# Choice of PSUM score bank from which ScalarE and VectorE read the projected queries in the attention stage

A Trainium2 kernel in raw Bass, reviewed for correctness before it was run.

## The reference

~~~python
import numpy as np
import jax
import jax.numpy as jnp
def _softmax(x, axis=-1):
    return jax.nn.softmax(x, axis=axis)
def _gelu(x):
    return jax.nn.gelu(x, approximate=True)
def _silu(x):
    return jax.nn.silu(x)
def _sigmoid(x):
    return jax.nn.sigmoid(x)
def _layernorm(x, axis=-1, eps=1e-05):
    m = jnp.mean(x, axis=axis, keepdims=True)
    v = jnp.var(x, axis=axis, keepdims=True)
    return (x - m) / jnp.sqrt(v + eps)
def _scatter_add(tgt, idx, src, axis=0):
    return tgt.at[idx].add(src)
def _segment_sum(src, seg, n):
    return jax.ops.segment_sum(src, seg, n)
kernel_name = 'mk_seq_postln_d1_jaxref_r8_bd2d6f'
def setup_inputs(seed: int=0):
    np.random.seed(seed)
    _w = jnp.asarray
    def _L0_attn_setup():
        import jax, jax.numpy as jnp
        import numpy as np
        import math
        B, S, H, M, NH = (4, 128, 128, 4096, 1)
        def _reference_tuple_inner(hidden_states, Wq, bq, Wk, bk, Wv, bv, Wo, bo, memory_keys, memory_values, memory_age):
            b, s, _ = hidden_states.shape
            q = (hidden_states @ Wq.T + bq).reshape(b, s, NH, -1)
            k = (hidden_states @ Wk.T + bk).reshape(b, s, NH, -1)
            v = (hidden_states @ Wv.T + bv).reshape(b, s, NH, -1)
            scores = jnp.einsum('bshd,hmd->bshm', q, memory_keys) / math.sqrt(H)
            probs = jax.nn.softmax(scores, axis=-1)
            mem_out = jnp.einsum('bshm,hmd->bshd', probs, memory_values)
            age = memory_age + 1.0
            importance = probs.sum(axis=(0, 1))
            _, upd_idx = jax.lax.top_k(age + (1.0 - importance), s)
            h_idx = jnp.arange(NH)[:, None]
            src_k = k[0, -1][:, None, :]
            src_v = v[0, -1][:, None, :]
            new_keys = memory_keys.at[h_idx, upd_idx].set(src_k)
            new_values = memory_values.at[h_idx, upd_idx].set(src_v)
            new_age = age.at[h_idx, upd_idx].set(0.0)
            output = mem_out.reshape(b, s, -1) @ Wo.T + bo
            access_counts = jnp.sum(probs > 0.01, axis=(0, 1))
            max_scores = jnp.max(scores, axis=-1).mean()
            memory_usage = jnp.mean((new_age > 0).astype(jnp.float32))
            return (output, access_counts, max_scores, memory_usage, new_keys, new_values, new_age)
        key = jax.random.key(seed)
        ks = jax.random.split(key, 12)
        init = lambda k, shape: jax.random.normal(k, shape, dtype=jnp.float32) * 0.02
        return {'hidden_states': jax.random.normal(ks[0], (B, S, H), dtype=jnp.float32), 'Wq': init(ks[1], (H, H)), 'bq': jnp.zeros((H,), jnp.float32), 'Wk': init(ks[2], (H, H)), 'bk': jnp.zeros((H,), jnp.float32), 'Wv': init(ks[3], (H, H)), 'bv': jnp.zeros((H,), jnp.float32), 'Wo': init(ks[4], (H, H)), 'bo': jnp.zeros((H,), jnp.float32), 'memory_keys': init(ks[5], (NH, M, H)), 'memory_values': init(ks[6], (NH, M, H)), 'memory_age': jnp.zeros((NH, M), jnp.float32)}
    _L0_attn_in = _L0_attn_setup()
    def _L0_ffn_setup():
        import jax, jax.numpy as jnp
        import numpy as np
        D_IN, D_HID = (128, 512)
        def _ternary(key, shape):
            return jax.random.randint(key, shape, -1, 2).astype(jnp.float32)
        def _tlin(x, w, s):
            return jnp.einsum('bsi,oi->bso', x, w) * s
        key = jax.random.key(seed)
        ks = jax.random.split(key, 12)
        inv = lambda fan: 1.0 / np.sqrt(fan).astype(np.float32)
        return {'x': jax.random.normal(ks[0], (4, 256, D_IN), dtype=jnp.float32), 'w1_w': _ternary(ks[1], (D_HID, D_IN)), 'w1_s': jax.random.uniform(ks[2], (D_HID,), dtype=jnp.float32) * inv(D_IN), 'w2_w': _ternary(ks[3], (D_HID, D_IN)), 'w2_s': jax.random.uniform(ks[4], (D_HID,), dtype=jnp.float32) * inv(D_IN), 'h1_w': _ternary(ks[5], (D_HID, D_HID)), 'h1_s': jax.random.uniform(ks[6], (D_HID,), dtype=jnp.float32) * inv(D_HID), 'h2_w': _ternary(ks[7], (D_HID, D_HID)), 'h2_s': jax.random.uniform(ks[8], (D_HID,), dtype=jnp.float32) * inv(D_HID), 'w3_w': _ternary(ks[9], (D_IN, D_HID)), 'w3_s': jax.random.uniform(ks[10], (D_IN,), dtype=jnp.float32) * inv(D_HID)}
    _L0_ffn_in = _L0_ffn_setup()
    _d = {'L0_attn_hidden_states': _L0_attn_in['hidden_states'], 'L0_attn_Wq': _L0_attn_in['Wq'], 'L0_attn_bq': _L0_attn_in['bq'], 'L0_attn_Wk': _L0_attn_in['Wk'], 'L0_attn_bk': _L0_attn_in['bk'], 'L0_attn_Wv': _L0_attn_in['Wv'], 'L0_attn_bv': _L0_attn_in['bv'], 'L0_attn_Wo': _L0_attn_in['Wo'], 'L0_attn_bo': _L0_attn_in['bo'], 'L0_attn_memory_keys': _L0_attn_in['memory_keys'], 'L0_attn_memory_values': _L0_attn_in['memory_values'], 'L0_attn_memory_age': _L0_attn_in['memory_age'], 'L0_ffn_w1_w': _L0_ffn_in['w1_w'], 'L0_ffn_w1_s': _L0_ffn_in['w1_s'], 'L0_ffn_w2_w': _L0_ffn_in['w2_w'], 'L0_ffn_w2_s': _L0_ffn_in['w2_s'], 'L0_ffn_h1_w': _L0_ffn_in['h1_w'], 'L0_ffn_h1_s': _L0_ffn_in['h1_s'], 'L0_ffn_h2_w': _L0_ffn_in['h2_w'], 'L0_ffn_h2_s': _L0_ffn_in['h2_s'], 'L0_ffn_w3_w': _L0_ffn_in['w3_w'], 'L0_ffn_w3_s': _L0_ffn_in['w3_s']}
    _x0 = _d['L0_attn_hidden_states']
    _d['L0_attn_hidden_states'] = jax.random.normal(jax.random.fold_in(jax.random.key(seed), 1), (32, 256, 128), dtype=_x0.dtype)
    del _x0
    return _d
def reference(L0_attn_hidden_states, L0_attn_Wq, L0_attn_bq, L0_attn_Wk, L0_attn_bk, L0_attn_Wv, L0_attn_bv, L0_attn_Wo, L0_attn_bo, L0_attn_memory_keys, L0_attn_memory_values, L0_attn_memory_age, L0_ffn_w1_w, L0_ffn_w1_s, L0_ffn_w2_w, L0_ffn_w2_s, L0_ffn_h1_w, L0_ffn_h1_s, L0_ffn_h2_w, L0_ffn_h2_s, L0_ffn_w3_w, L0_ffn_w3_s):
    def _L0_attn_ref(hidden_states, Wq, bq, Wk, bk, Wv, bv, Wo, bo, memory_keys, memory_values, memory_age):
        import jax, jax.numpy as jnp
        import numpy as np
        import math
        B, S, H, M, NH = (4, 128, 128, 4096, 1)
        def _reference_tuple_inner(hidden_states, Wq, bq, Wk, bk, Wv, bv, Wo, bo, memory_keys, memory_values, memory_age):
            b, s, _ = hidden_states.shape
            q = (hidden_states @ Wq.T + bq).reshape(b, s, NH, -1)
            k = (hidden_states @ Wk.T + bk).reshape(b, s, NH, -1)
            v = (hidden_states @ Wv.T + bv).reshape(b, s, NH, -1)
            scores = jnp.einsum('bshd,hmd->bshm', q, memory_keys) / math.sqrt(H)
            probs = jax.nn.softmax(scores, axis=-1)
            mem_out = jnp.einsum('bshm,hmd->bshd', probs, memory_values)
            age = memory_age + 1.0
            importance = probs.sum(axis=(0, 1))
            _, upd_idx = jax.lax.top_k(age + (1.0 - importance), s)
            h_idx = jnp.arange(NH)[:, None]
            src_k = k[0, -1][:, None, :]
            src_v = v[0, -1][:, None, :]
            new_keys = memory_keys.at[h_idx, upd_idx].set(src_k)
            new_values = memory_values.at[h_idx, upd_idx].set(src_v)
            new_age = age.at[h_idx, upd_idx].set(0.0)
            output = mem_out.reshape(b, s, -1) @ Wo.T + bo
            access_counts = jnp.sum(probs > 0.01, axis=(0, 1))
            max_scores = jnp.max(scores, axis=-1).mean()
            memory_usage = jnp.mean((new_age > 0).astype(jnp.float32))
            return (output, access_counts, max_scores, memory_usage, new_keys, new_values, new_age)
        return _reference_tuple_inner(hidden_states, Wq, bq, Wk, bk, Wv, bv, Wo, bo, memory_keys, memory_values, memory_age)[0]
    def _L0_ffn_ref(x, w1_w, w1_s, w2_w, w2_s, h1_w, h1_s, h2_w, h2_s, w3_w, w3_s):
        import jax, jax.numpy as jnp
        import numpy as np
        D_IN, D_HID = (128, 512)
        def _ternary(key, shape):
            return jax.random.randint(key, shape, -1, 2).astype(jnp.float32)
        def _tlin(x, w, s):
            return jnp.einsum('bsi,oi->bso', x, w) * s
        h = jax.nn.silu(_tlin(x, w1_w, w1_s)) * _tlin(x, w2_w, w2_s)
        h = jax.nn.gelu(_tlin(h, h1_w, h1_s), approximate=False)
        h = jax.nn.gelu(_tlin(h, h2_w, h2_s), approximate=False)
        return _tlin(h, w3_w, w3_s)
    x = L0_attn_hidden_states
    x = _layernorm(x + _L0_attn_ref(x, L0_attn_Wq, L0_attn_bq, L0_attn_Wk, L0_attn_bk, L0_attn_Wv, L0_attn_bv, L0_attn_Wo, L0_attn_bo, L0_attn_memory_keys, L0_attn_memory_values, L0_attn_memory_age), axis=-1)
    x = _layernorm(x + _L0_ffn_ref(x, L0_ffn_w1_w, L0_ffn_w1_s, L0_ffn_w2_w, L0_ffn_w2_s, L0_ffn_h1_w, L0_ffn_h1_s, L0_ffn_h2_w, L0_ffn_h2_s, L0_ffn_w3_w, L0_ffn_w3_s), axis=-1)
    return x
_drawn_inputs = setup_inputs
def setup_inputs(seed=0):
    import zlib
    import numpy as np
    out = dict(_drawn_inputs(seed))
    spreads = {'L0_attn_bq': (0.0, 2.0),
     'L0_attn_bk': (0.0, 0.1),
     'L0_attn_bv': (0.0, 0.1),
     'L0_attn_bo': (0.0, 0.79),
     'L0_attn_memory_age': (0.0, 0.1)}
    factors = {'L0_attn_Wq': 64.0,
     'L0_attn_Wo': 64.0,
     'L0_attn_memory_keys': 64.0,
     'L0_attn_memory_values': 60.707,
     'L0_ffn_w1_w': 8.0,
     'L0_ffn_w1_s': 8.0,
     'L0_ffn_w2_w': 8.0,
     'L0_ffn_w2_s': 8.0,
     'L0_ffn_h1_w': 8.0,
     'L0_ffn_h1_s': 8.0,
     'L0_ffn_h2_w': 8.0,
     'L0_ffn_h2_s': 8.0,
     'L0_ffn_w3_w': 8.0,
     'L0_ffn_w3_s': 8.0}
    for name, (base, spread) in spreads.items():
        noise = np.random.default_rng([zlib.crc32(name.encode()), seed]).standard_normal(out[name].shape)
        drawn = base * np.exp(spread * noise) if base else spread * noise
        out[name] = jnp.asarray(drawn.astype(out[name].dtype))
    for name, factor in factors.items():
        out[name] = (out[name] * factor).astype(out[name].dtype)
    return out
~~~

## The kernel before

This version failed with a data race:

~~~text
PsumBankConflict: PSUM bank conflict (core 0): Activation READ(s_ps) and the earlier DVE READ(s_ps) both use PSUM bank 2, partitions 0-31, and nothing orders them: the earlier instruction is DVE instruction #9 and engine Activation is only synchronized with DVE instructions through #8. Two engines may not access one 2048-byte PSUM bank within the same 32-partition quadrant at the same time, reads included and whether or not their bytes overlap (here partitions 0-127 on DVE and 0-127 on Activation): the bank is one single-ported RAM per partition and the hardware does not arbitrate. On trn2 the NEFF runs to completion and NRT reports TRAINIUM_NC_ERROR_TYPE_PSUM_COLLISION (NRT_EXEC_COMPLETED_WITH_ERR, code 1004), a colliding read can return corrupted data and a colliding Activation or DVE write is mostly dropped; measured for every pairing of a PE write, an Activation read or write and a DVE read or write in one block, clean across quadrants and across banks. Order the two with a semaphore wait, or put them on different banks. (neuron-cc's scheduler fences such pairs, in a pass concourse does not run; Tile serializes the accesses to each PSUM bank.)
[cut]
~~~

~~~python
from contextlib import ExitStack
import numpy as np
import concourse.bass as bass
from concourse import mybir
FP32 = mybir.dt.float32
FP32R = mybir.dt.float32r
FP16 = mybir.dt.float16
ALU = mybir.AluOpType
ACT = mybir.ActivationFunctionType
AX = mybir.AxisListType
P = 128
TOKENS = 32 * 256
SLOTS = 4096
HID = 512
SCALE = float(P) ** -0.5
LIFT = 10.0
EPS = 1e-5
PAIRS = TOKENS // (2 * P)
SC = 512
STEPS = 2 * SLOTS // SC
PIECE = 1024
PIECES = SLOTS // PIECE
T_LAG = 4
PV_LAG = 6
BT = 512
BLOCKS = TOKENS // BT
HC = HID // P
W_AT, W_COLS = {}, 0
for _name, _cols in (("w1", HID), ("w2", HID), ("h1", HC * HID), ("h2", HC * HID), ("w3", HC * P)):
    W_AT[_name] = W_COLS
    W_COLS += _cols
def at_least(eng, sem, value):
    if isinstance(value, int) and value <= 0:
        return
    eng.wait_ge(sem, value)
def valid(index, end):
    return not isinstance(index, int) or 0 <= index < end
def attention(nc, xT, wqT, bq, kT, v, weights, o_dram, den, keys, w_raw, low_max):
    ctx = ExitStack()
    with ctx:
        def sb(name, shape, dt):
            return ctx.enter_context(nc.sbuf_tensor(name, shape, dt))
        def sem(name):
            return ctx.enter_context(nc.semaphore(name))
        k_hi, k_lo = keys[:, 0:SLOTS], keys[:, SLOTS:2 * SLOTS]
        v_hi = sb("v_hi", [P, SLOTS // P, P], FP32R)
        v_lo = sb("v_lo", [P, SLOTS // P, P], FP32R)
        s_buf = sb("s_buf", [P, 2, SLOTS], FP32)
        p16 = sb("p16", [P, 2, 2, 2, SLOTS], FP16)
        pT = sb("pT", [P, 4, 2, 4 * P], FP32R)
        q_buf = sb("q_buf", [P, 2, 2, 2 * P], FP32R)
        x_in = sb("x_in", [P, 2 * P], FP32)
        o_tmp = sb("o_tmp", [P, 2 * P], FP32)
        o_sum = sb("o_sum", [P, 2 * P], FP32)
        ident = sb("ident", [P, P], FP16)
        wq = sb("wq", [P, P], FP32)
        bq_col = sb("bq_col", [P, 1], FP32)
        part_max = sb("part_max", [P, 2, PIECES], FP32)
        row_max = sb("row_max", [P, 2], FP32)
        bias = sb("bias", [P, 2], FP32)
        low_parts = sb("low_parts", [P, 4], FP32)
        k_raw = p16[:, 0, 1, :, :].rearrange("p a n -> p (a n)").bitcast(FP32)
        v_raw = p16[:, 1, 1, :, :].rearrange("p a n -> p (a n)").bitcast(FP32)
        s_ps = ctx.enter_context(nc.psum_tensor("s_ps", [P, 2, PIECE], FP32))
        t_ps = ctx.enter_context(nc.psum_tensor("t_ps", [P, 2, 2, 4 * P], FP16))
        o_ps = ctx.enter_context(nc.psum_tensor("o_ps", [P, 2, 4 * P], FP32))
        k_loaded = [sem(f"k_loaded{n}") for n in range(PIECES)]
        v_loaded, wq_loaded, bq_loaded, w_loaded = map(sem, ("v_loaded", "wq_loaded", "bq_loaded", "w_loaded"))
        x_loaded, q_projected, q_high, q_split = map(sem, ("x_loaded", "q_projected", "q_high", "q_split"))
        ident_ready, k_high, k_split, v_high, v_split = map(sem, ("ident_ready", "k_high", "k_split", "v_high", "v_split"))
        scored, bias_ready, exped, highed, split = map(sem, ("scored", "bias_ready", "exped", "highed", "split"))
        scores_moved, row_maxed = sem("scores_moved"), sem("row_maxed")
        transposed, pT_ready, pv_done = map(sem, ("transposed", "pT_ready", "pv_done"))
        o_half, o_ready, o_stored = sem("o_half"), sem("o_ready"), sem("o_stored")
        w_high, w_low, w_maxed, low_found = map(sem, ("w_high", "w_low", "w_maxed", "low_found"))
        v_hi_flat = v_hi[:, :, :].rearrange("p c d -> p (c d)")
        v_lo_flat = v_lo[:, :, :].rearrange("p c d -> p (c d)")
        def piece(t, n):
            return t[:, n * PIECE:(n + 1) * PIECE]
        def frames(eng, frame):
            frame(0, 0)
            frame(1, 1)
            with eng.Fori(1, PAIRS // 2 - 1) as half:
                frame(half * 2, 0)
                frame(half * 2 + 1, 1)
            for f in range(PAIRS - 2, PAIRS + 2):
                frame(f, f % 2)
        def unit_bank(par, j):
            return (par + j + (j >= PIECES)) % 2
        block_ctx = ctx.enter_context(nc.Block())
        @block_ctx.sync
        def _(sp):
            def load_x(pair):
                sp.dma_start(x_in[:, :], xT[:, bass.ds(pair * 2 * P, 2 * P)]).then_inc(x_loaded, 16)
            load_x(0)
            sp.dma_start(wq[:, :], wqT).then_inc(wq_loaded, 16)
            for n in range(PIECES):
                sp.dma_start(piece(k_raw, n), piece(kT, n)).then_inc(k_loaded[n], 16)
                if n == 0:
                    sp.dma_start(bq_col[:, :], bq).then_inc(bq_loaded, 16)
            sp.wait_ge(q_projected, 1)
            load_x(1)
            sp.dma_start(v_raw.rearrange("p (c d) -> p c d", d=P), v).then_inc(v_loaded, 16)
            for name, t in weights.items():
                rows = t.shape[0] // P
                cols = rows * t.shape[1]
                sp.dma_start(w_raw[:, W_AT[name]:W_AT[name] + cols].rearrange("p (k n) -> p k n", k=rows),
                             t.rearrange("(k p) n -> p k n", p=P)).then_inc(w_loaded, 16)
            def frame(f, par):
                if valid(f + 2, PAIRS):
                    sp.wait_ge(q_projected, f + 2)
                    load_x(f + 2)
                if valid(f - 2, PAIRS):
                    sp.wait_ge(o_ready, f - 1)
                    sp.dma_start(o_dram[:, bass.ds((f - 2) * 2 * P, 2 * P)], o_sum[:, :]).then_inc(o_stored, 16)
            frames(sp, frame)
            sp.wait_ge(o_stored, 16 * PAIRS)
        @block_ctx.gpsimd
        def _(pool):
            nc.gpsimd.memset(ident[:, :], 0.0).then_inc(ident_ready, 1)
            pool.wait_ge(ident_ready, 1)
            nc.gpsimd.affine_select(out=ident[:, :], in_=ident[:, :], compare_op=ALU.not_equal, fill=1.0, base=0,
                                    pattern=[[-1, P]], channel_multiplier=1).then_inc(ident_ready, 1)
            pool.wait_ge(w_maxed, 4)
            nc.gpsimd.partition_all_reduce(low_max[:, :], low_parts[:, 3:4], P, bass.bass_isa.ReduceOp.max).then_inc(low_found, 1)
            pool.wait_ge(low_found, 1)
        @block_ctx.scalar
        def _(act):
            def q_high_part(p, par):
                act.wait_ge(q_projected, p + 1)
                at_least(act, scored, 8 * p - 8)
                nc.scalar.activation(q_buf[:, par, 0, :], s_ps[:, 1 - par if p is 0 else par, 0:2 * P], ACT.Identity,
                                     bias=bq_col[:, :]).then_inc(q_high, 1)
            act.wait_ge(bq_loaded, 16)
            q_high_part(0, 0)
            for n in range(PIECES):
                act.wait_ge(k_loaded[n], 16)
                nc.scalar.activation(piece(k_hi, n), piece(k_raw, n), ACT.Copy).then_inc(k_high, 1)
            def exp_half(p, tile, half):
                act.wait_ge(bias_ready, 2 * p + tile + 1)
                s = s_buf[:, tile, half * SLOTS // 2:(half + 1) * SLOTS // 2]
                nc.scalar.activation(s, s, ACT.Exp, bias=bias[:, tile:tile + 1], scale=SCALE,
                                     accum_out=den[:, bass.ds(4 * p + 2 * tile + half, 1)]).then_inc(exped, 1)
            def frame(f, par):
                for t in range(STEPS):
                    u = 16 * f + (t - 16 - T_LAG)
                    if valid(u, 16 * PAIRS):
                        act.wait_ge(transposed, u + 1)
                        at_least(act, pv_done, u - 3)
                        nc.scalar.activation(pT[:, t % 4, :, :], t_ps[:, t % 2, :, :], ACT.Copy).then_inc(pT_ready, 1)
                    if t == 8 and valid(f + 1, PAIRS):
                        q_high_part(f + 1, 1 - par)
                    if t in (0, 2) and valid(f - 1, PAIRS):
                        exp_half(f - 1, 1, t // 2)
                    if t in (8, 10) and valid(f, PAIRS):
                        exp_half(f, 0, (t - 8) // 2)
                    if f is 0 and t == 10:
                        act.wait_ge(v_loaded, 16)
                        nc.scalar.activation(v_hi_flat, v_raw, ACT.Copy).then_inc(v_high, 1)
                    if t == PV_LAG and valid(f - 2, PAIRS):
                        act.wait_ge(pv_done, 16 * f - 16)
                        at_least(act, o_ready, f - 2)
                        nc.scalar.activation(o_tmp[:, :], o_ps[:, par, 2 * P:], ACT.Copy).then_inc(o_half, 1)
            frames(act, frame)
        @block_ctx.vector
        def _(dve):
            def q_low_part(p, par):
                dve.wait_ge(q_high, p + 1)
                nc.vector.scalar_tensor_tensor(out=q_buf[:, par, 1, :], in0=s_ps[:, 1 - par if p is 0 else par, 0:2 * P],
                                               scalar=bq_col[:, :], in1=q_buf[:, par, 0, :].bitcast(FP32),
                                               op0=ALU.add, op1=ALU.subtract).then_inc(q_split, 1)
            q_low_part(0, 0)
            for n in range(PIECES):
                dve.wait_ge(k_high, n + 1)
                nc.vector.tensor_tensor(piece(k_lo, n), piece(k_raw, n), piece(k_hi, n).bitcast(FP32), ALU.subtract).then_inc(k_split, 1)
            def p_high(p, tile, k, par):
                dve.wait_ge(exped, 4 * p + 2 * tile + k // 2 + 1)
                if tile == 0 and k == 0:
                    at_least(dve, transposed, 16 * p - 16)
                nc.vector.tensor_copy(piece(p16[:, par, tile, 0, :], k), piece(s_buf[:, tile, :], k)).then_inc(highed, 1)
            def p_low(p, tile, k, par):
                dve.wait_ge(highed, 8 * p + 4 * tile + k + 1)
                nc.vector.tensor_tensor(piece(p16[:, par, tile, 1, :], k), piece(s_buf[:, tile, :], k),
                                        piece(p16[:, par, tile, 0, :], k), ALU.subtract).then_inc(split, 1)
            def find_low_weights():
                dve.wait_ge(w_loaded, 16 * len(weights))
                dve.wait_ge(scored, 8 * PAIRS)
                nc.vector.tensor_copy(keys[:, 0:W_COLS], w_raw[:, :]).then_inc(w_high, 1)
                dve.wait_ge(w_high, 1)
                room = 2 * SLOTS - W_COLS
                for n, at in enumerate(range(0, W_COLS, room)):
                    cols = min(room, W_COLS - at)
                    left = keys[:, W_COLS:W_COLS + cols]
                    at_least(dve, w_maxed, n)
                    nc.vector.tensor_tensor(left, w_raw[:, at:at + cols], keys[:, at:at + cols].bitcast(FP32),
                                            ALU.subtract).then_inc(w_low, 1)
                    dve.wait_ge(w_low, n + 1)
                    nc.vector.reduce_max(low_parts[:, n:n + 1], left.bitcast(FP32), AX.X, apply_absolute_value=True).then_inc(w_maxed, 1)
                dve.wait_ge(w_maxed, 3)
                nc.vector.reduce_max(low_parts[:, 3:4], low_parts[:, 0:3], AX.X).then_inc(w_maxed, 1)
            def frame(f, par):
                for j in range(2 * PIECES):
                    tile, k = divmod(j, PIECES)
                    before = (f - 1, 1, k, 1 - par) if tile == 0 else (f, 0, k, par)
                    if valid(before[0], PAIRS):
                        p_high(*before)
                    if valid(f, PAIRS):
                        dve.wait_ge(scored, 8 * f + j + 1)
                        if k == 0:
                            at_least(dve, split, 8 * f - 4 + 4 * tile)
                        nc.vector.tensor_scalar(piece(s_buf[:, tile, :], k), s_ps[:, unit_bank(par, j), :], 1.0, None,
                                                ALU.mult, ALU.max, accum_out=part_max[:, tile, k:k + 1]).then_inc(scores_moved, 1)
                        if k == PIECES - 1:
                            dve.wait_ge(scores_moved, 8 * f + j + 1)
                            nc.vector.reduce_max(row_max[:, tile:tile + 1], part_max[:, tile, :], AX.X).then_inc(row_maxed, 1)
                            dve.wait_ge(row_maxed, 2 * f + tile + 1)
                            nc.vector.tensor_scalar(bias[:, tile:tile + 1], row_max[:, tile:tile + 1], -SCALE, LIFT,
                                                    ALU.mult, ALU.add).then_inc(bias_ready, 1)
                    if j == PIECES and valid(f + 1, PAIRS):
                        q_low_part(f + 1, 1 - par)
                    if valid(before[0], PAIRS):
                        p_low(*before)
                    if f is 0 and j >= PIECES:
                        dve.wait_ge(v_high, 1)
                        nc.vector.tensor_tensor(piece(v_lo_flat, k), piece(v_raw, k), piece(v_hi_flat, k).bitcast(FP32),
                                                ALU.subtract).then_inc(v_split, 1)
                    if j == 4 and valid(f - 2, PAIRS):
                        dve.wait_ge(o_half, f - 1)
                        at_least(dve, o_stored, 16 * (f - 2))
                        nc.vector.tensor_tensor(o_sum[:, :], o_ps[:, par, 0:2 * P], o_tmp[:, :], ALU.add).then_inc(o_ready, 1)
                if f is PAIRS:
                    find_low_weights()
            frames(dve, frame)
        @block_ctx.tensor
        def _(pe):
            def q_project(p, bank):
                pe.wait_ge(x_loaded, 16 * (p + 1))
                nc.tensor.matmul(s_ps[:, bank, 0:2 * P], wq[:, :], x_in[:, :], start=True, stop=True).then_inc(q_projected, 1)
            pe.wait_ge(wq_loaded, 16)
            q_project(0, 1)
            def frame(f, par):
                if f is 0:
                    pe.wait_ge(q_split, 1)
                if f is 1:
                    pe.wait_ge(ident_ready, 2)
                for t in range(STEPS):
                    u = 16 * f + (t - 16 - T_LAG)
                    if valid(u, 16 * PAIRS):
                        p, pp, s = (f - 1, 1 - par, t - T_LAG) if t >= T_LAG else (f - 2, par, t + 16 - T_LAG)
                        if s % 4 == 0:
                            pe.wait_ge(split, 8 * p + 4 + s // 4 + 1)
                        at_least(pe, pT_ready, u - 1)
                        for c in range(2):
                            for part in range(2):
                                for tile in range(2):
                                    at = (2 * s + c) * P
                                    last = nc.tensor.transpose(
                                        t_ps[:, t % 2, c, (2 * part + tile) * P:(2 * part + tile + 1) * P],
                                        p16[:, pp, tile, part, at:at + P], ident[:, :])
                        last.then_inc(transposed, 1)
                    if valid(f, PAIRS):
                        tile, c = divmod(t, STEPS // 2)
                        j = t // 2
                        if t == STEPS // 2 and valid(f + 1, PAIRS):
                            at_least(pe, scores_moved, 8 * f + 3)
                            q_project(f + 1, par)
                        if t % 2 == 0:
                            if j == PIECES + 1 and valid(f + 1, PAIRS):
                                pe.wait_ge(q_split, f + 2)
                            elif j == PIECES + 1:
                                pe.wait_ge(scores_moved, 8 * f + 4)
                            else:
                                at_least(pe, scores_moved, 8 * f + j - 1 + (j == PIECES))
                            if f is 0 and tile == 0:
                                pe.wait_ge(k_split, j + 1)
                        out = s_ps[:, unit_bank(par, j), (t % 2) * SC:(t % 2 + 1) * SC]
                        q_h = q_buf[:, par, 0, tile * P:(tile + 1) * P]
                        q_l = q_buf[:, par, 1, tile * P:(tile + 1) * P]
                        k_h, k_l = k_hi[:, c * SC:(c + 1) * SC], k_lo[:, c * SC:(c + 1) * SC]
                        nc.tensor.matmul(out, q_h, k_h, start=True, stop=False)
                        nc.tensor.matmul(out, q_h, k_l, start=False, stop=False)
                        last = nc.tensor.matmul(out, q_l, k_h, start=False, stop=True)
                        if t % 2 == 1:
                            last.then_inc(scored, 1)
                    w = 16 * f + (t - 16 - PV_LAG)
                    if valid(w, 16 * PAIRS):
                        p, pp, s = (f - 1, 1 - par, t - PV_LAG) if t >= PV_LAG else (f - 2, par, t + 16 - PV_LAG)
                        pe.wait_ge(pT_ready, w + 1)
                        if s == 0:
                            at_least(pe, o_ready, p - 1)
                            if f is 1:
                                pe.wait_ge(v_split, PIECES)
                        for c in range(2):
                            first, final = s == 0 and c == 0, s == STEPS - 1 and c == 1
                            nc.tensor.matmul(o_ps[:, pp, :], v_hi[:, 2 * s + c, :], pT[:, (t - PV_LAG) % 4, c, :],
                                             start=first, stop=False, skip_group_check=True)
                            last = nc.tensor.matmul(o_ps[:, pp, 0:2 * P], v_lo[:, 2 * s + c, :],
                                                    pT[:, (t - PV_LAG) % 4, c, 0:2 * P],
                                                    start=False, stop=final, skip_group_check=True)
                        last.then_inc(pv_done, 1)
            frames(pe, frame)
def ffn(nc, x_rows, woT, bo, scale_cols, o_dram, den, keys, w_raw, low_max, out_rows):
    ctx = ExitStack()
    with ctx:
        def sb(name, shape, dt):
            return ctx.enter_context(nc.sbuf_tensor(name, shape, dt))
        def sem(name):
            return ctx.enter_context(nc.semaphore(name))
        w_hi = keys[:, 0:W_COLS]
        w_lo = sb("w_lo", [P, W_COLS], FP32R)
        wo_raw = sb("wo_raw", [P, P], FP32)
        wo_hi = sb("wo_hi", [P, P], FP32R)
        wo_lo = sb("wo_lo", [P, P], FP32R)
        scales = sb("scales", [P, 4 * HC + 1], FP32)
        bo_all = sb("bo_all", [P, P], FP32)
        den_sum = sb("den_sum", [P, TOKENS // P], FP32)
        rden = sb("rden", [P, TOKENS // P], FP32)
        ident = sb("ident2", [P, P], FP32)
        minus_half = sb("minus_half", [P, 4], FP32)
        eps = sb("eps", [P, 4], FP32)
        spare = sb("spare", [P, 2], FP32)
        o_in = sb("o_in", [P, 2, BT], FP32)
        x_in = sb("x_in2", [P, 2, 4, P], FP32)
        xb = sb("xb", [P, 4, P], FP32)
        o_hi = sb("o_hi", [P, BT], FP32R)
        o_lo = sb("o_lo", [P, BT], FP32R)
        z1 = sb("z1", [P, 4, P], FP32)
        x1 = sb("x1", [P, 4, P], FP32)
        stats = sb("stats", [P, 2, 4, 6], FP32)
        moments = sb("moments", [P, 2, 4, 2], FP32)
        rstd = sb("rstd", [P, 2, 4], FP32)
        var_eps = sb("var_eps", [P, 2, 4], FP32)
        x1T = sb("x1T", [P, TOKENS], FP32)
        x1_hi = sb("x1_hi", [P, BT], FP32R)
        x1_lo = sb("x1_lo", [P, BT], FP32R)
        gate = sb("gate", [P, 2, BT], FP32)
        prod = sb("prod", [P, 2, BT], FP32)
        gelu = sb("gelu", [P, 2, 2, BT], FP32)
        h_hi = sb("h_hi", [P, 3, HC, BT], FP32R)
        h_lo = sb("h_lo", [P, 3, HC, BT], FP32R)
        z2T = sb("z2T", [P, BT], FP32)
        y_out = sb("y_out", [P, 2, 4, P], FP32)
        ring = ctx.enter_context(nc.psum_tensor("ring", [P, 4, BT], FP32))
        y3_ps = ctx.enter_context(nc.psum_tensor("y3_ps", [P, BT], FP32))
        y_ps = ctx.enter_context(nc.psum_tensor("y_ps", [P, 4, P], FP32))
        x1_ps = ctx.enter_context(nc.psum_tensor("x1_ps", [P, BT], FP32))
        z2_ps = ctx.enter_context(nc.psum_tensor("z2_ps", [P, 4, P], FP32))
        wo_loaded, small_loaded = sem("wo_loaded"), sem("small_loaded")
        wo_high, wo_split, w_split, rden_ready, const_ready = map(
            sem, ("wo_high", "wo_split", "w_split", "rden_ready", "const_ready"))
        o_loaded = [sem("oo_loaded0"), sem("oo_loaded1")]
        x_loaded = [sem("xx_loaded0"), sem("xx_loaded1")]
        o_high, o_split, xb_ready, y_done = map(sem, ("o_high", "o_split", "xb_ready", "y_done"))
        z1_ready, stats1_ready, moments1_ready, var1_ready, rstd1_ready, x1_ready = map(
            sem, ("z1_ready", "stats1_ready", "moments1_ready", "var1_ready", "rstd1_ready", "x1_ready"))
        x1_transposed, x1T_ready, x1_high, x1_split = map(sem, ("x1_transposed", "x1T_ready", "x1_high", "x1_split"))
        in_done, mid1_done, mid2_done = map(sem, ("in_done", "mid1_done", "mid2_done"))
        gated, prod_ready, prod_high, in_split = map(sem, ("gated", "prod_ready", "prod_high", "in_split"))
        gelu_f = [sem("gelu_f1"), sem("gelu_f2")]
        gelu_h = [sem("gelu_h1"), sem("gelu_h2")]
        gelu_split = [sem("gelu_split1"), sem("gelu_split2")]
        y3_done, z2T_ready, z2_transposed = map(sem, ("y3_done", "z2T_ready", "z2_transposed"))
        stats2_ready, moments2_ready, var2_ready, rstd2_ready, y_ready = map(
            sem, ("stats2_ready", "moments2_ready", "var2_ready", "rstd2_ready", "y_ready"))
        waited = sem("waited")
        y_stored = [sem("y_stored0"), sem("y_stored1")]
        def weight(t, name, k, j, width=HID):
            o = W_AT[name] + k * width + j * P
            return t[:, o:o + P]
        FIRST, LAST = -2, BLOCKS
        def turns(eng, turn):
            for i in range(FIRST, 2):
                turn(i, i // 2, i % 2)
            n = (BLOCKS - 4) // 2
            with eng.Fori(1, 1 + n) as half:
                turn(half * 2, half, 0)
                turn(half * 2 + 1, half, 1)
            for i in range(2 + 2 * n, LAST + 1):
                turn(i, i // 2, i % 2)
        block_ctx = ctx.enter_context(nc.Block())
        @block_ctx.sync
        def _(sp):
            def load(b, par, b2):
                sp.dma_start(o_in[:, par, :], o_dram[:, bass.ds(b * BT, BT)]).then_inc(o_loaded[par], 16)
                sp.dma_start(x_in[:, par, :, :], x_rows[:, bass.ds(b * 4, 4), :]).then_inc(x_loaded[par], 16)
            sp.dma_start(wo_raw[:, :], woT).then_inc(wo_loaded, 16)
            load(0, 0, 0)
            load(1, 1, 0)
            for n, t in enumerate(scale_cols):
                sp.dma_start(scales[:, n * HC:n * HC + t.shape[1]], t).then_inc(small_loaded, 16)
            sp.dma_start(bo_all[:, :], bo.partition_broadcast(P)).then_inc(small_loaded, 16)
            def turn(i, i2, par):
                if valid(i - 1, BLOCKS):
                    sp.wait_ge(y_ready, 4 * i)
                    sp.dma_start(out_rows[:, bass.ds(4 * (i - 1), 4), :], y_out[:, 1 - par, :, :]).then_inc(y_stored[1 - par], 16)
                if valid(i + 2, BLOCKS) and valid(i + 4, BLOCKS):
                    sp.wait_ge(o_split, i + 3)
                    sp.wait_ge(xb_ready, i + 3)
                    load(i + 4, par, 0)
            for i in range(FIRST, 2):
                turn(i, i // 2, i % 2)
            n = (BLOCKS - 6) // 2
            with sp.Fori(1, 1 + n) as half:
                turn(half * 2, half, 0)
                turn(half * 2 + 1, half, 1)
            for i in range(2 + 2 * n, LAST + 1):
                turn(i, i // 2, i % 2)
            for par in range(2):
                sp.wait_ge(y_stored[par], 16 * BLOCKS // 2)
        @block_ctx.gpsimd
        def _(pool):
            nc.gpsimd.memset(ident[:, :], 0.0).then_inc(const_ready, 1)
            nc.gpsimd.memset(minus_half[:, :], -0.5).then_inc(const_ready, 1)
            nc.gpsimd.memset(eps[:, :], EPS).then_inc(const_ready, 1)
            pool.wait_ge(const_ready, 3)
            nc.gpsimd.affine_select(out=ident[:, :], in_=ident[:, :], compare_op=ALU.not_equal, fill=1.0, base=0,
                                    pattern=[[-1, P]], channel_multiplier=1).then_inc(const_ready, 1)
            pool.wait_ge(small_loaded, 6 * 16)
            def add_bias(b, b2, par):
                pool.wait_ge(x_loaded[par], 16 * b2 + 16)
                at_least(pool, z1_ready, 4 * b)
                nc.gpsimd.tensor_tensor(xb[:, :, :], x_in[:, par, :, :],
                                        bo_all[:, :].unsqueeze(1).broadcast_to([P, 4, P]), ALU.add).then_inc(xb_ready, 1)
            def inverse_deviation(b, which, moments_ready, var_ready, ready):
                pool.wait_ge(moments_ready, 4 * b + 4)
                nc.gpsimd.tensor_tensor(var_eps[:, which, :], moments[:, which, :, 1], eps[:, :], ALU.add).then_inc(var_ready, 1)
                pool.wait_ge(var_ready, b + 1)
                nc.gpsimd.tensor_tensor(rstd[:, which, :], var_eps[:, which, :], minus_half[:, :], ALU.pow).then_inc(ready, 1)
            def turn(i, i2, par):
                if valid(i + 2, BLOCKS):
                    add_bias(i + 2, i2 + 1, par)
                if valid(i - 1, BLOCKS):
                    inverse_deviation(i - 1, 1, moments2_ready, var2_ready, rstd2_ready)
                if valid(i + 2, BLOCKS):
                    inverse_deviation(i + 2, 0, moments1_ready, var1_ready, rstd1_ready)
            turns(pool, turn)
        @block_ctx.scalar
        def _(act):
            act.wait_ge(wo_loaded, 16)
            nc.scalar.activation(wo_hi[:, :], wo_raw[:, :], ACT.Copy).then_inc(wo_high, 1)
            act.wait_ge(small_loaded, 6 * 16)
            def o_high_part(b, b2, par):
                act.wait_ge(o_loaded[par], 16 * b2 + 16)
                at_least(act, y_done, b)
                nc.scalar.activation(o_hi[:, :], o_in[:, par, :], ACT.Copy).then_inc(o_high, 1)
            def gates(b):
                for j in range(HC + 1):
                    if j < HC:
                        act.wait_ge(in_done, 8 * b + 2 * j + 1)
                        at_least(act, prod_ready, 4 * b + j - 1)
                        nc.scalar.activation(gate[:, j % 2, :], ring[:, (2 * j) % 4, :], ACT.Silu,
                                             scale=scales[:, j:j + 1]).then_inc(gated, 1)
                    if j >= 1:
                        act.wait_ge(prod_ready, 4 * b + j)
                        if j == 1:
                            at_least(act, mid1_done, 4 * b)
                        nc.scalar.activation(h_hi[:, 0, j - 1, :], prod[:, (j - 1) % 2, :], ACT.Copy).then_inc(prod_high, 1)
            def gelus(b, layer, done, used_by):
                col = (1 + layer) * HC
                for j in range(HC):
                    act.wait_ge(done, 4 * b + j + 1)
                    at_least(act, gelu_split[layer - 1], 4 * b + j - 1)
                    nc.scalar.activation(gelu[:, layer - 1, j % 2, :], ring[:, j, :], ACT.Gelu,
                                         scale=scales[:, col + j:col + j + 1]).then_inc(gelu_f[layer - 1], 1)
                    if j == 0:
                        at_least(act, *used_by)
                    nc.scalar.activation(h_hi[:, layer, j, :], ring[:, j, :], ACT.Gelu,
                                         scale=scales[:, col + j:col + j + 1]).then_inc(gelu_h[layer - 1], 1)
            def turn(i, i2, par):
                if valid(i + 2, BLOCKS):
                    o_high_part(i + 2, i2 + 1, par)
                if valid(i + 1, BLOCKS):
                    gates(i + 1)
                if valid(i, BLOCKS):
                    gelus(i, 2, mid2_done, (y3_done, i))
                if valid(i + 2, BLOCKS):
                    act.wait_ge(x1_transposed, i + 3)
                    nc.scalar.activation(x1T[:, bass.ds((i + 2) * BT, BT)], x1_ps[:, :], ACT.Copy).then_inc(x1T_ready, 1)
                if valid(i + 1, BLOCKS):
                    gelus(i + 1, 1, mid1_done, (mid2_done, 4 * (i + 1)))
            turns(act, turn)
        @block_ctx.vector
        def _(dve):
            nc.vector.tensor_tensor(den_sum[:, :], den[:, 0::2], den[:, 1::2], ALU.add).then_inc(rden_ready, 1)
            dve.wait_ge(rden_ready, 1)
            nc.vector.reciprocal(rden[:, :], den_sum[:, :]).then_inc(rden_ready, 1)
            dve.wait_ge(wo_high, 1)
            nc.vector.tensor_tensor(wo_lo[:, :], wo_raw[:, :], wo_hi[:, :].bitcast(FP32), ALU.subtract).then_inc(wo_split, 1)
            low = dve.value_load(low_max[0:1, 0:1].bitcast(mybir.dt.int32))
            with dve.If(low > 0):
                nc.vector.tensor_tensor(w_lo[:, :], w_raw[:, :], w_hi.bitcast(FP32), ALU.subtract).then_inc(w_split, 1)
            with dve.Else():
                nc.vector.memset(spare[:, 0:1], 0.0).then_inc(w_split, 1)
            dve.wait_ge(rden_ready, 2)
            def o_low_part(b, b2, par):
                dve.wait_ge(o_high, b + 1)
                nc.vector.tensor_tensor(o_lo[:, :], o_in[:, par, :], o_hi[:, :].bitcast(FP32), ALU.subtract).then_inc(o_split, 1)
            def products(b):
                for j in range(HC + 1):
                    if j < HC:
                        dve.wait_ge(gated, 4 * b + j + 1)
                        dve.wait_ge(in_done, 8 * b + 2 * j + 2)
                        at_least(dve, prod_high, 4 * b + j - 1)
                        at_least(dve, in_split, 4 * b + j - 1)
                        nc.vector.scalar_tensor_tensor(out=prod[:, j % 2, :], in0=ring[:, (2 * j + 1) % 4, :],
                                                       scalar=scales[:, HC + j:HC + j + 1], in1=gate[:, j % 2, :],
                                                       op0=ALU.mult, op1=ALU.mult).then_inc(prod_ready, 1)
                    if j >= 1:
                        dve.wait_ge(prod_high, 4 * b + j)
                        nc.vector.tensor_tensor(h_lo[:, 0, j - 1, :], prod[:, (j - 1) % 2, :],
                                                h_hi[:, 0, j - 1, :].bitcast(FP32), ALU.subtract).then_inc(in_split, 1)
            def gelu_low(b, layer, j):
                dve.wait_ge(gelu_h[layer - 1], 4 * b + j + 1)
                nc.vector.tensor_tensor(h_lo[:, layer, j, :], gelu[:, layer - 1, j % 2, :],
                                        h_hi[:, layer, j, :].bitcast(FP32), ALU.subtract).then_inc(gelu_split[layer - 1], 1)
            def moments_of(b, which, src, stats_ready, moments_ready):
                for s in range(4):
                    nc.vector.bn_stats(stats[:, which, s, :], src[:, s, :]).then_inc(stats_ready, 1)
                dve.wait_ge(stats_ready, 4 * b + 4)
                nc.vector.memset(spare[:, which:which + 1], 0.0).then_inc(waited, 1)
                for s in range(4):
                    nc.vector.bn_aggr(moments[:, which, s, :], stats[:, which, s, :]).then_inc(moments_ready, 1)
            def normalise(b, which, src, dst, rstd_ready, ready):
                dve.wait_ge(rstd_ready, b + 1)
                for s in range(4):
                    nc.vector.tensor_scalar(dst[:, s, :], src[:, s, :], moments[:, which, s, 0:1], rstd[:, which, s:s + 1],
                                            ALU.subtract, ALU.mult).then_inc(ready, 1)
            def turn(i, i2, par):
                if valid(i + 2, BLOCKS):
                    o_low_part(i + 2, i2 + 1, par)
                if valid(i + 1, BLOCKS):
                    products(i + 1)
                if valid(i - 1, BLOCKS):
                    dve.wait_ge(z2_transposed, i)
                    moments_of(i - 1, 1, z2_ps, stats2_ready, moments2_ready)
                if valid(i + 2, BLOCKS):
                    dve.wait_ge(y_done, i + 3)
                    dve.wait_ge(xb_ready, i + 3)
                    at_least(dve, x1_ready, 4 * (i + 2))
                    for s in range(4):
                        nc.vector.scalar_tensor_tensor(out=z1[:, s, :], in0=y_ps[:, s, :],
                                                       scalar=rden[:, bass.ds(4 * (i + 2) + s, 1)], in1=xb[:, s, :],
                                                       op0=ALU.mult, op1=ALU.add).then_inc(z1_ready, 1)
                    dve.wait_ge(z1_ready, 4 * (i + 3))
                    moments_of(i + 2, 0, z1, stats1_ready, moments1_ready)
                if valid(i - 1, BLOCKS):
                    at_least(dve, y_stored[1 - par], 16 * (i2 - 1 + par))
                    normalise(i - 1, 1, z2_ps, y_out[:, 1 - par, :, :], rstd2_ready, y_ready)
                if valid(i, BLOCKS):
                    gelu_low(i, 2, 0)
                if valid(i + 2, BLOCKS):
                    at_least(dve, x1_transposed, i + 2)
                    normalise(i + 2, 0, z1, x1, rstd1_ready, x1_ready)
                if valid(i, BLOCKS):
                    for j in range(1, HC):
                        gelu_low(i, 2, j)
                if valid(i + 1, BLOCKS):
                    gelu_low(i + 1, 1, 0)
                if valid(i + 2, BLOCKS):
                    dve.wait_ge(x1T_ready, i + 3)
                    at_least(dve, in_done, 8 * (i + 2))
                    src = x1T[:, bass.ds((i + 2) * BT, BT)]
                    nc.vector.tensor_copy(x1_hi[:, :], src).then_inc(x1_high, 1)
                    dve.wait_ge(x1_high, i + 3)
                    nc.vector.tensor_tensor(x1_lo[:, :], src, x1_hi[:, :].bitcast(FP32), ALU.subtract).then_inc(x1_split, 1)
                if valid(i + 1, BLOCKS):
                    for j in range(1, HC):
                        gelu_low(i + 1, 1, j)
                if valid(i, BLOCKS):
                    dve.wait_ge(y3_done, i + 1)
                    at_least(dve, z2_transposed, i)
                    nc.vector.scalar_tensor_tensor(out=z2T[:, :], in0=y3_ps[:, :], scalar=scales[:, 4 * HC:4 * HC + 1],
                                                   in1=x1T[:, bass.ds(i * BT, BT)], op0=ALU.mult, op1=ALU.add).then_inc(z2T_ready, 1)
            turns(dve, turn)
        @block_ctx.tensor
        def _(pe):
            pe.wait_ge(w_split, 1)
            pe.wait_ge(wo_split, 1)
            pe.wait_ge(const_ready, 4)
            def split_products(out, pairs, sem_done, low_weights):
                for n, (wh, wl, hh, hl) in enumerate(pairs):
                    final = n == len(pairs) - 1
                    nc.tensor.matmul(out, wh, hh, start=n == 0, stop=False)
                    last = nc.tensor.matmul(out, wh, hl, start=False, stop=final and not low_weights)
                    if low_weights:
                        last = nc.tensor.matmul(out, wl, hh, start=False, stop=final)
                last.then_inc(sem_done, 1)
            def layer(out, name, j, src, sem_done, low_weights, width=HID):
                split_products(out, [(weight(w_hi, name, k, j, width), weight(w_lo, name, k, j, width),
                                      h_hi[:, src, k, :], h_lo[:, src, k, :]) for k in range(HC)], sem_done, low_weights)
            def turn(i, i2, par, low_weights):
                if valid(i + 1, BLOCKS):
                    b = i + 1
                    pe.wait_ge(x1_split, b + 1)
                    for j in range(HC):
                        for n, name in enumerate(("w1", "w2")):
                            bank = (2 * j + n) % 4
                            if j < 2:
                                at_least(pe, gelu_h[0], 4 * i + bank + 1)
                            elif n == 0:
                                pe.wait_ge(gated, 4 * b + j - 1)
                            else:
                                pe.wait_ge(prod_ready, 4 * b + j - 1)
                            split_products(ring[:, bank, :], [(weight(w_hi, name, 0, j), weight(w_lo, name, 0, j),
                                                               x1_hi[:, :], x1_lo[:, :])], in_done, low_weights)
                if valid(i - 1, BLOCKS):
                    pe.wait_ge(z2T_ready, i)
                    at_least(pe, y_ready, 4 * (i - 1))
                    for s in range(4):
                        last = nc.tensor.transpose(z2_ps[:, s, :], z2T[:, s * P:(s + 1) * P], ident[:, :])
                    last.then_inc(z2_transposed, 1)
                if valid(i + 2, BLOCKS):
                    pe.wait_ge(o_split, i + 3)
                    at_least(pe, z1_ready, 4 * (i + 2))
                    wh, wl = wo_hi[:, :], wo_lo[:, :]
                    for s in range(4):
                        oh, ol = o_hi[:, s * P:(s + 1) * P], o_lo[:, s * P:(s + 1) * P]
                        nc.tensor.matmul(y_ps[:, s, :], oh, wh, start=True, stop=False)
                        nc.tensor.matmul(y_ps[:, s, :], oh, wl, start=False, stop=False)
                        last = nc.tensor.matmul(y_ps[:, s, :], ol, wh, start=False, stop=True)
                    last.then_inc(y_done, 1)
                if valid(i, BLOCKS):
                    pe.wait_ge(gelu_split[0], 4 * i + 4)
                    for j in range(HC):
                        if valid(i + 1, BLOCKS):
                            pe.wait_ge(prod_ready, 4 * (i + 1) + 3 + j // 2)
                        else:
                            pe.wait_ge(gelu_h[0], 4 * i + j + 1)
                        layer(ring[:, j, :], "h2", j, 1, mid2_done, low_weights)
                if valid(i + 2, BLOCKS):
                    pe.wait_ge(x1_ready, 4 * (i + 3))
                    at_least(pe, x1T_ready, i + 2)
                    for s in range(4):
                        last = nc.tensor.transpose(x1_ps[:, s * P:(s + 1) * P], x1[:, s, :], ident[:, :])
                    last.then_inc(x1_transposed, 1)
                if valid(i + 1, BLOCKS):
                    pe.wait_ge(in_split, 4 * (i + 1) + 4)
                    for j in range(HC):
                        if valid(i, BLOCKS):
                            pe.wait_ge(gelu_h[1], 4 * i + j + 1)
                        else:
                            pe.wait_ge(prod_ready, 4 * (i + 1) + 3 + j // 2)
                        layer(ring[:, j, :], "h1", j, 0, mid1_done, low_weights)
                if valid(i, BLOCKS):
                    pe.wait_ge(gelu_split[1], 4 * i + 4)
                    at_least(pe, z2T_ready, i)
                    layer(y3_ps[:, :], "w3", 0, 2, y3_done, low_weights, P)
            low = pe.value_load(low_max[0:1, 0:1].bitcast(mybir.dt.int32))
            with pe.If(low > 0):
                turns(pe, lambda i, i2, par: turn(i, i2, par, True))
            with pe.Else():
                turns(pe, lambda i, i2, par: turn(i, i2, par, False))
def program(nc, t, out):
    o_dram = nc.dram_tensor("o_scratch", (P, TOKENS), FP32).ap()
    with (
        nc.sbuf_tensor("den", [P, 2 * TOKENS // P], FP32) as den,
        nc.sbuf_tensor("keys", [P, 2 * SLOTS], FP32R) as keys,
        nc.sbuf_tensor("w_raw", [P, W_COLS], FP32) as w_raw,
        nc.sbuf_tensor("low_max", [P, 1], FP32) as low_max,
    ):
        weights = {"w1": t["w1T"], "w2": t["w2T"], "h1": t["h1T"], "h2": t["h2T"], "w3": t["w3T"]}
        attention(nc, t["xT"], t["wqT"], t["bq"], t["kT"], t["v"].rearrange("(c p) d -> p c d", p=P), weights,
                  o_dram, den, keys, w_raw, low_max)
        rows = "(t p) d -> p t d"
        ffn(nc, t["x"].rearrange(rows, p=P), t["woT"], t["bo"], (t["s1"], t["s2"], t["s_h1"], t["s_h2"], t["s3"]),
            o_dram, den, keys, w_raw, low_max, out.rearrange(rows, p=P))
def kernel(**inputs):
    import concourse.bacc as bacc
    from concourse.bass_utils import run_bass_kernel_spmd
    a = {n: np.asarray(v) for n, v in inputs.items()}
    x = a["L0_attn_hidden_states"].reshape(TOKENS, P)
    lay = np.ascontiguousarray
    arrays = {
        "x": lay(x), "xT": lay(x.T), "wqT": lay(a["L0_attn_Wq"].T), "woT": lay(a["L0_attn_Wo"].T),
        "bq": lay(a["L0_attn_bq"].reshape(P, 1)), "bo": lay(a["L0_attn_bo"]),
        "kT": lay(a["L0_attn_memory_keys"][0].T), "v": lay(a["L0_attn_memory_values"][0]),
        "w1T": lay(a["L0_ffn_w1_w"].T), "w2T": lay(a["L0_ffn_w2_w"].T), "h1T": lay(a["L0_ffn_h1_w"].T),
        "h2T": lay(a["L0_ffn_h2_w"].T), "w3T": lay(a["L0_ffn_w3_w"].T),
        "s1": lay(a["L0_ffn_w1_s"].reshape(HC, P).T), "s2": lay(a["L0_ffn_w2_s"].reshape(HC, P).T),
        "s_h1": lay(a["L0_ffn_h1_s"].reshape(HC, P).T), "s_h2": lay(a["L0_ffn_h2_s"].reshape(HC, P).T),
        "s3": lay(a["L0_ffn_w3_s"].reshape(P, 1)),
    }
    nc = bacc.Bacc("TRN2", target_bir_lowering=False, num_devices=1)
    t = {n: nc.dram_tensor(f"in_{n}", v.shape, mybir.dt.from_np(v.dtype), kind="ExternalInput").ap()
         for n, v in arrays.items()}
    out = nc.dram_tensor("out_0", (TOKENS, P), FP32, kind="ExternalOutput").ap()
    program(nc, t, out)
    r = run_bass_kernel_spmd(nc, [{f"in_{n}": v for n, v in arrays.items()}], core_ids=[0])
    return r.results[0]["out_0"].reshape(32, 256, P)
~~~

## The change

TensorE projects the next pair's queries into whichever half of `s_ps` the current score stream leaves idle. ScalarE then makes the rounded high part and VectorE the remainder. The change has both readers take half `1 - par` for every pair, where `par` is the parity of the pair whose queries are read. The first pair and all later pairs then follow one rule that matches where `q_project` writes.

~~~diff
--- before.py
+++ after.py
@@ -128,9 +128,9 @@
         def _(act):
             def q_high_part(p, par):
                 act.wait_ge(q_projected, p + 1)
                 at_least(act, scored, 8 * p - 8)
-                nc.scalar.activation(q_buf[:, par, 0, :], s_ps[:, 1 - par if p is 0 else par, 0:2 * P], ACT.Identity,
+                nc.scalar.activation(q_buf[:, par, 0, :], s_ps[:, 1 - par, 0:2 * P], ACT.Identity,
                                      bias=bq_col[:, :]).then_inc(q_high, 1)
             act.wait_ge(bq_loaded, 16)
             q_high_part(0, 0)
             for n in range(PIECES):
@@ -165,9 +165,9 @@
         @block_ctx.vector
         def _(dve):
             def q_low_part(p, par):
                 dve.wait_ge(q_high, p + 1)
-                nc.vector.scalar_tensor_tensor(out=q_buf[:, par, 1, :], in0=s_ps[:, 1 - par if p is 0 else par, 0:2 * P],
+                nc.vector.scalar_tensor_tensor(out=q_buf[:, par, 1, :], in0=s_ps[:, 1 - par, 0:2 * P],
                                                scalar=bq_col[:, :], in1=q_buf[:, par, 0, :].bitcast(FP32),
                                                op0=ALU.add, op1=ALU.subtract).then_inc(q_split, 1)
             q_low_part(0, 0)
             for n in range(PIECES):
~~~

## The check

The check is the build for the chip, then a run in the instruction-level simulator with its race detector on. The run must end, and the outputs must be finite and agree with the reference within bounds. The ways it can end:

A. it passes
B. a data race: two accesses to the same memory (SBUF, PSUM or DRAM) that nothing orders, a PSUM bank conflict among them
C. a semaphore race: a wait that different increments can meet, or an increment or clear that is not ordered with a wait and can change what the wait sees
D. deadlock or hang: instructions wait on each other for ever, whether the build finds the cycle, the simulator stops, or the run times out
E. NaN or inf turns up in an output or on the way
F. wrong values: finite, but they differ from the reference by more than the check allows
G. a read of memory that was never written or still holds another tile's data, or an access out of bounds
H. the build refuses the kernel: no space, an operand or instruction that the hardware rules do not allow, or a check of the builder such as low-precision accumulation
I. the chip stops the program with an error

## The review, before the run

**Bank of the queries (the change).** In frame f, `q_project(f + 1, par)` writes half `par` of `s_ps`. The readers are called as `q_high_part(f + 1, 1 - par)` and `q_low_part(f + 1, 1 - par)`. Inside them `1 - par` is therefore the frame's `par`, the half that was written. For pair 0, `q_project(0, 1)` meets `q_high_part(0, 0)`, so half 1. The loop passes literal parities 0 and 1, so the rule holds there too.

**PSUM conflicts on `s_ps`.** With par = 0, `unit_bank` gives halves 0,1,0,1 for j = 0..3 and 1,0,1,0 for j = 4..7.
- Half `par` is last read by VectorE at j = 2. TensorE waits `at_least(pe, scores_moved, 8 * f + 3)` before projecting, and ScalarE waits `q_projected`. ScalarE is thus ordered after VectorE instruction #8 in frame 0, exactly what the old message granted.
- VectorE's j = 3 and j = 4 reads use half `1 - par`, so they may overlap ScalarE's read.
- `q_low_part` waits `q_high`. Unit j = 5, the next write to half `par`, waits `q_split, f + 2`.
- Unit j = 4 waits `8f+4`, j = 6 waits `8f+5`, j = 7 waits `8f+6`. The next frame's j = 0 and j = 1 wait `8f+7` and `8f+8`. Each covers the previous occupant.

**`q_buf`.** Pair p reuses pair p-2's slot. `at_least(act, scored, 8 * p - 8)` covers its matmuls, and VectorE inherits that through `q_high`.

**`s_buf`, `bias`.** `exped` runs 4p+1..4p+4, in the order the waits expect. `split` must reach 8f-4 (tile 0) or 8f (tile 1) before new scores overwrite a tile. `bias` is rewritten only after the exps that read it were seen through `exped`.

**`p16`.** Reuse waits `transposed` 16p-16, all of pair p-2. `k_raw` and `v_raw` alias the tile-1 halves. They are consumed in setup and frame 0, before pair 0 tile 1 (frame 1) and pair 1 tile 1 (frame 2).

**`t_ps`, `pT`, `o_ps`.** `t_ps` has two one-bank slots guarded by `pT_ready` u-1. `pT` has four slots guarded by `pv_done` u-3. The read slot `(t - PV_LAG) % 4` equals the written `t % 4` two steps earlier. ScalarE and VectorE read one `o_ps` bank in turn through `o_half`, and TensorE returns after `o_ready` p-1.

**Deadlock.** The tight ring is TensorE t = 10 waiting `q_split`. That needs VectorE j = 4, which needs `exped` 4f+1 and `q_high` from ScalarE t = 8, plus `scored` 8f+5 from TensorE t = 9. ScalarE t = 8 needs TensorE t = 8 and `bias_ready` from VectorE j = 3. All come earlier. The tail frames 30..33 drain u to 511 and w to 511.

**DMA semaphores.** `x_loaded` and `o_stored` have one transfer outstanding per wait. `w_loaded` is awaited in full, 5 × 16.

**FFN block.** The `ring` banks follow `gated`, `prod_ready` and `gelu_h` with the right offsets. The `y_stored` count 16·(i2-1+par) equals the earlier stores of that slot. `h_hi` reuse waits `mid1_done`, `mid2_done` or `y3_done`. `in_done` is 8 per block. Tracing turn i across the engines gives no cycle.

**Uninitialised reads.** `w_lo` is unwritten when the weights have no low part, but then the other branch leaves it unread. The ternary weights times 8 should be exact.

**Numerics.** Scores use three split products. The exponential is lifted to at most e^10 ≈ 22026, inside fp16, and kept as high plus low. `den` sums the fp32 exponentials.

**Build.** The earlier version already built and ran to VectorE #9, and the edit changes only an index.

**Least trust:** everything after VectorE #9 is unproven by that run, above all the long chain around t = 8 to 10 and the partly overlapping accumulation in `o_ps`. No gap was found in either.

Chances: A 86%, B 4%, C 1%, D 2%, E 1%, F 4%, G 1%, H 1%, I 0%.
Forecast: A.

## The result

The version passed the check.

## Why

**What the edit repaired.** In frame 0, `q_project(f + 1, par)` writes half 0 of `s_ps` for pair 1. The earlier readers were called as `q_high_part(f + 1, 1 - par)`, so they saw `par` = 1. For `p` = 1, `1 - par if p is 0 else par` gave half 1, which holds scores.

The earlier run shows this. `s_ps` spans four PSUM banks. The message names bank 2, which fits the first bank of half 1.

VectorE's instructions count out as follows, from #1: one `q_low_part`, four `k_lo` pieces (#2 to #5), then the score moves j = 0 to 3 (#6 to #9). Move j = 3 reads `unit_bank(0, 3)` = 1, also half 1.

ScalarE was synchronised through #8, which is j = 2. That is the reach of `at_least(pe, scores_moved, 8 * f + 3)`, passed on through `q_projected`. Beyond the race, the old index named scores where the queries were meant; no comparison of values is shown for that run.

**Why the new index is ordered.** With `1 - par`, both readers use the half the projection wrote.
- VectorE's last score read there is j = 2, inside the 8f + 3 wait. Moves j = 3 and j = 4 use the other half, so ScalarE may overlap them.
- VectorE's own query read follows `dve.wait_ge(q_high, p + 1)`.
- The next write to that half is unit j = 5, behind `pe.wait_ge(q_split, f + 2)`. Pair p brings `q_split` to p + 1, so f + 2 means pair f + 1 is split, and through `q_high` that ScalarE has also read.
- For pair 0 the projection goes to half 1 and the call has `par` = 0, so the same rule serves. `if f is 0: pe.wait_ge(q_split, 1)` holds the first scores back.

**Small slips (not run).** A wait of 8f + 2 before the projection would leave its write unordered with the j = 2 read. Changing only one of the two readers would leave the other on the wrong half. Dropping the j = 5 wait on `q_split` would let new scores overwrite queries still being read.

**Other risky places.**
- `q_buf` alternates by pair. `at_least(act, scored, 8 * p - 8)` is the completion of pair p - 2, the slot's last user.
- The tightest ring is TensorE t = 10 waiting for `q_split`. It needs VectorE's j = 4 work, which needs ScalarE's t = 8 and TensorE's t = 9. All lie earlier in code order, so the ring stays open.
- `o_ps` accumulates 512 columns from `v_hi` and adds `v_lo` into the first 256. Only the first matmul has `start`, and it covers all 512 columns. The bank's next use waits on `o_ready`.
- The exponential is lifted to at most e^10, about 22026, which fits fp16. The remainder is kept in a second fp16.

**What the evidence does not settle.** The pass shows the whole set of waits and values held in one simulated run; it does not show that each wait is needed. Nor is it shown which FFN branch ran. The ternary weights times 8 suggest a zero low part, so the `low_weights` path with `w_lo` may never have executed.

## On a chip

The skill page on PSUM says the hardware does not arbitrate two engines on one bank and quadrant, and that the run then ends with status 1004; the waits in the code exclude such pairs on `s_ps` whatever the timing, but no chip run is shown. Nothing shown settles whether the chip's float32r products and activation results match the simulator closely enough for the same bounds.

## The review in hindsight

The forecast was right. The deciding step was following the argument through the call: "Inside them `1 - par` is therefore the frame's `par`, the half that was written." The review then placed the score moves by half and found j = 2 as the last read before the projection. It matched the 8f + 3 wait to "exactly what the old message granted", so the failed run became a check on its own count.

It also closed the far side, the j = 5 write behind `q_split`, and the frame-crossing waits for j = 0 and j = 1.

It was fair in saying that everything past VectorE #9 was unproven by the earlier run. One limit deserved more words: the `low_weights` branch is covered only as an uninitialised read of `w_lo`. That the run may leave the branch unexercised is left to be inferred from "should be exact."

## What to carry to other kernels

When a producer and its readers choose a buffer half by parity, write out the value each receives at its call site, because one name may stand for the frame's parity in one function and the next pair's in another. A PSUM bank conflict between two readers may mean one of them reads the wrong bank, so check the index before adding a wait. After moving a read to another bank, recheck both sides: the last reader before the write there, and the next writer after the read. Check also every other engine's access to that bank in between, reads included.
